# A change to a kernel

A Trainium2 kernel in raw Bass. Each change is traced through the code before it is run; then its result is given, and at the end why.

## The inputs

From the reference program:

~~~python
kernel_name = 'mk_decoder_postln_d1_seqx_r8_9449c5'
~~~

The reference program's inputs, by name, type and shape:

~~~text
x: float32 [32, 64, 128]
ctx_1024: float32 [32, 64, 128]
mask_BxS2_bf1: bool [32, 64]
L0_attn_beta: float32 [16]
L0_attn_Wq: float32 [128, 128]
L0_attn_bq: float32 [128]
L0_attn_Wk: float32 [128, 128]
L0_attn_bk: float32 [128]
L0_attn_Wv: float32 [128, 128]
L0_attn_bv: float32 [128]
L0_attn_Wo: float32 [128, 128]
L0_attn_bo: float32 [128]
L0_xattn_W_q: float32 [128, 128]
L0_xattn_W_kv: float32 [128, 256]
L0_xattn_W_c: float32 [128, 128]
L0_ffn_w_gate: float32 [128, 8]
L0_ffn_c_fc: float32 [8, 128, 384]
L0_ffn_c_proj: float32 [8, 192, 128]
~~~

## The kernel

This version passes the check below. Parts that the changes do not touch are left out, as marked.

~~~python
from contextlib import ExitStack
import numpy as np
import concourse.bass as bass
from concourse import mybir
ALU = mybir.AluOpType
ACT = mybir.ActivationFunctionType
AX = mybir.AxisListType
F32 = mybir.dt.float32
BF16 = mybir.dt.bfloat16
U32 = mybir.dt.uint32
U8 = mybir.dt.uint8
S, B, C = 32, 64, 128
N = S * B
H, D = 16, 8
T = 128
NT = N // T
CT = 4
CH = CT * T
NC = N // CH
G = 4
I = H // G
V9 = D + 1
E, K2, CAP = 8, 2, 512
F = 192
FR = F - 128
ROW = C + 2
EPS = 1e-5
POOL_HEADS, ACT_HEADS, DMA_HEADS = range(0, 7), range(7, 11), range(11, H)
YS = 6
POOL_SINES = 3
PAIR = [i ^ 1 for i in range(32)]
UNUSED = 1e6
K_ID, K_TRI, K_CAUSAL = 0, 128, 256
K_COSQ, K_SINQ, K_COSK, K_SINK = 288, 352, 416, 480
K_RANK, K_BASE, K_COEF, K_HEAD = 544, 552, 560, 564
K_COLS = K_HEAD + H
def constants():
    k = np.zeros((128, K_COLS), np.float32)
    k[:, K_ID:K_ID + 128] = np.eye(128)
    k[:, K_TRI:K_TRI + 128] = np.triu(np.ones((128, 128)), 1)
    s = np.arange(S)
    k[:, K_CAUSAL:K_CAUSAL + S] = (s[None, :] >= (np.arange(128) % S)[:, None])
    w = (1.0 / np.float32(10000.0) ** (np.arange(1, D + 1, 2, dtype=np.float32) / np.float32(D))).astype(np.float32)
    angle = np.arange(1, B + 1, dtype=np.float32)[None, :] * w[(np.arange(C) % D) // 2][:, None]
    sign = np.where(np.arange(C) % 2 == 0, -1.0, 1.0)[:, None]
    scale = 1.0 / np.sqrt(np.float64(D))
    k[:, K_COSQ:K_COSQ + B] = np.cos(angle) * scale
    k[:, K_SINQ:K_SINQ + B] = np.sin(angle) * sign * scale
    k[:, K_COSK:K_COSK + B] = np.cos(angle)
    k[:, K_SINK:K_SINK + B] = np.sin(angle) * sign
    k[:, K_RANK:K_RANK + E] = E - np.arange(E)
    k[:, K_BASE:K_BASE + E] = CAP * np.arange(E)
    rest = np.float64(-1e9)
    for r in range(3):
        bits = np.array([rest], np.float32).view(np.uint32) & np.uint32(0xFFFF0000)
        part = bits.view(np.float32)[0]
        k[r, K_COEF:K_COEF + 3] = (1.0, part, -part)
        rest -= np.float64(part)
    assert rest == 0
# ... lines 60 to 65 left out
def decoder_layer(nc, xT_d, ctxT_d, mask_d, cols_d, bv_d, w1_d, w2_d, wg_d, fc_d, proj_d, const_d, dest_d, blank_d, out):
    with ExitStack() as ctx:
        def sb(name, shape, dt=F32):
            return ctx.enter_context(nc.sbuf_tensor(name, shape, dt))
        def sem(name):
            return ctx.enter_context(nc.semaphore(name))
        slots_d = nc.dram_tensor("slots_d", (E * CAP, ROW), F32, kind="Internal").ap()
        picks_d = nc.dram_tensor("picks_d", (K2 * N, C), F32, kind="Internal").ap()
# ... lines 74 to 103 left out
        O = [sb(f"O{i}", [128, G, I, D]) for i in range(2)]
        OT = [sb(f"OT{i}", [128, T]) for i in range(2 * CT)]
        stats = sb("stats", [128, 3 * NT, 6])
        mv = sb("mv", [128, 3 * NT, 2])
        lnv = sb("lnv", [128, 3 * NT])
        r0 = sb("r0", [128, 3 * NT])
        r1 = sb("r1", [128, 3 * NT])
        rstd = sb("rstd", [128, 3 * NT])
        shift = sb("shift", [128, NT])
        mx2 = sb("mx2", [128, 2, H])
# ... lines 114 to 121 left out
        blank_sb, zero_sb = cosq[:, 0:4 * ROW], cosq[:, 5 * ROW:5 * ROW + 4 * C]
        qT2, kT2 = ([xT[:, (2 * n + i) * CH:(2 * n + i + 1) * CH] for i in range(2)] for n in range(2))
        ra, rb = xlin, ebuf
        SC = [soft[:, 4 + 2 * i:6 + 2 * i, :].rearrange("p a (h b) -> p (a h) b", b=B) for i in range(2)]
        PT = [work[:, 2 * i:2 * i + 2, :].rearrange("p a (h k s) -> p (a h) k s", k=2, s=S) for i in range(2)]
# ... lines 127 to 146 left out
        Y = [wide[i][:, 0:4, :].rearrange("p a (t c) -> p (a t) c", c=C) for i in range(2)]
        Z = wide[0][:, 4:8, :].rearrange("p a (t c) -> p (a t) c", c=C)
        R = wide[1][:, 4:8, :].rearrange("p a (t c) -> p (a t) c", c=C)
        PS = [ctx.enter_context(nc.psum_tensor(f"PS{i}", [128, 512], F32)) for i in range(3)]
        PSS = [ctx.enter_context(nc.psum_tensor(f"PSS{i}", [128, 2, 512], F32)) for i in range(2)]
        PS7 = ctx.enter_context(nc.psum_tensor("PS7", [128, 512], F32))
# ... lines 153 to 156 left out
        z_wide = [sem(f"z_wide{i}") for i in range(2)]
        z_small, z_cos, z_vb, z_vb1 = sem("z_small"), sem("z_cos"), sem("z_vb"), sem("z_vb1")
        init_d = sem("init_d")
        widened = [sem(f"widened{i}") for i in range(2)]
        wide_pool, wide_act = sem("wide_pool"), sem("wide_act")
        t_ready = sem("t_ready")
        rope_cos, rope_sin = sem("rope_cos"), sem("rope_sin")
        act_chain, dve_chain, pool_chain = sem("act_chain"), sem("dve_chain"), sem("pool_chain")
        sc_ready, xb_ready = sem("sc_ready"), sem("xb_ready")
        tabs_ready, rows_ready, ones_ready = sem("tabs_ready"), sem("rows_ready"), sem("ones_ready")
        pe_qk, pe_v1, pe_s1, pe_pv, pe_out, pe_t1 = (sem(n) for n in ("pe_qk", "pe_v1", "pe_s1", "pe_pv", "pe_out", "pe_t1"))
        sp_abs, sp_lin, sp_exp, sp_ln, sp_done = (sem(n) for n in ("sp_abs", "sp_lin", "sp_exp", "sp_ln", "sp_done"))
        p1_ready, v1_ready = sem("p1_ready"), sem("v1_ready")
        rden_ready, o_norm, o_ready = sem("rden_ready"), sem("o_norm"), sem("o_ready")
        max_ready = sem("max_ready")
        mv_ready, r0_ready, normed = sem("mv_ready"), sem("r0_ready"), sem("normed")
        x1T_ready = sem("x1T_ready")
        pe_rope, rope_mul, rope_done = sem("pe_rope"), sem("rope_mul"), sem("rope_done")
        pe_v2, v2_ready, pe_s2, sub_done, exp_done, pt_ready = (
            sem(n) for n in ("pe_v2", "v2_ready", "pe_s2", "sub_done", "exp_done", "pt_ready"))
        pe_t2, x2T_ready, pe_gate, gate_sub, gate_exp, mem_ready, pe_cum, slot_ready = (
            sem(n) for n in ("pe_t2", "x2T_ready", "pe_gate", "gate_sub", "gate_exp", "mem_ready", "pe_cum", "slot_ready"))
        scattered = sem("scattered")
        et_in = [sem(f"et_in{e}") for e in range(E)]
        pe_te, xeT_ready, pe_h, sil_ready, hid_ready, pe_y, ys_ready = (
            sem(n) for n in ("pe_te", "xeT_ready", "pe_h", "sil_ready", "hid_ready", "pe_y", "ys_ready"))
        picked = [sem(f"picked{e}") for e in range(E)]
        y_in = [sem(f"y_in{c}") for c in range(NC)]
        shift_ready = sem("shift_ready")
        y_sum, stored = sem("y_sum"), sem("stored")
        def col(a, b=None):
            return cst[:, a:(a + 1 if b is None else b)]
        ident = cst[:, K_ID:K_ID + 128]
        ROPES = [("k", 0), ("k", 1), ("q", 0), ("q", 1)] + [(w, c) for c in range(2, NC) for w in "kq"]
        def out_psum(t):
            return (PSS[1][:, 0, :] if t < NT else PS[0])[:, (t % CT) * 128:(t % CT) * 128 + 128]
        pv_psum = PS7[:, 0:I * G * V9]
        gate_psum = PS[1][:, (CT + 1) * E:(2 * CT + 1) * E]
        cum_psum = PS[1][:, 0:(CT + 1) * E]
        def scatter(pool, c):
            if c == 0:
                pool.wait_ge(init_d, 16 * 2 * E)
            pool.wait_ge(slot_ready, c + 1)
            pool.wait_ge(normed, NT + CT * (c + 1))
            for t in range(c * CT, (c + 1) * CT):
                for k in range(K2):
                    pool.indirect_dma_start(out=slots_d, out_offset=bass.IndirectOffsetOnAxis(ap=slot[:, t, k:k + 1], axis=0),
                                            in_=xrow[:, t, k, :], in_offset=None,
                                            bounds_check=E * CAP - 1, oob_is_err=False).then_inc(scattered, 16)
        def widened_dma(u):
            return 16 * len(DMA_HEADS) * (u // 2 + 1)
        def widen_wait(eng, u):
            if u < NC:
                eng.wait_ge(sp_done, 2 * u + 1)
            else:
                eng.wait_ge(rope_done, ROPES.index(("k", u - NC)) + 1)
            if 2 <= u < NC + 2:
                eng.wait_ge(pe_s1, CT * (u - 1))
            elif u >= NC + 2:
                eng.wait_ge(pe_s2, CT * (u - 1 - NC))
        def narrow(u):
            return (qT if u < NC else kT2)[u % 2]
        def widen_pool(pool, u):
            widen_wait(pool, u)
            for h in POOL_HEADS:
                ins = pool.tensor_scalar(wide[u % 2][:, h, :], narrow(u)[:, :], col(K_HEAD + h), 0.0, ALU.mult, ALU.add)
            ins.then_inc(wide_pool, 1)
        def widen_act(act, u):
            widen_wait(act, u)
            for h in ACT_HEADS:
                ins = act.activation(wide[u % 2][:, h, :], narrow(u)[:, :], ACT.Copy, scale=col(K_HEAD + h))
            ins.then_inc(wide_act, 1)
        def weigh(act, e):
            act.wait_ge(pe_y, e + 1)
            if e >= YS:
                act.wait_ge(picked[e - YS], 16 * CT)
            for j in range(CT):
                act.activation(ys[e % YS][:, j, :], PS7[:, j * C:(j + 1) * C], ACT.Copy,
                               scale=et[e][:, j, C + 1:C + 2]).then_inc(ys_ready, 1)
        def expert_psum(e):
            if e % 2:
                return PSS[1][:, 0, :], PSS[1][:, 1, :], PS[1][:, :]
            return PSS[0][:, 0, :], PSS[0][:, 1, :], PS[2][:, :]
        def routed(k):
            return [c for c in range(NC) if k == CT * c + (12 if c == NC - 2 else 13)]
        def by_s(ap):
            return ap[:, :].rearrange("p (s b) -> p s b", b=B)
        def rope_table(w, c, key_col, q_tab):
            if w == "k":
                return cst[:, None, key_col:key_col + B].to_broadcast([128, CH // B, B])
            return by_s(q_tab[:, c * CH:(c + 1) * CH])
        def rope_products(dve, n):
            w, c = ROPES[n]
            dve.wait_ge(pe_rope, n + 1)
            if ROPES[n] == ("q", 0):
                dve.wait_ge(tabs_ready, 2)
            if n >= 2:
                dve.wait_ge(rope_done, n - 1)
            dve.stream_shuffle(rb[n % 2][:, :], PS[1][:, :], PAIR).then_inc(rope_cos, 1)
            dve.tensor_tensor(by_s(ra[n % 2]), by_s(PS[1]), rope_table(w, c, K_COSK, cosq), ALU.mult).then_inc(rope_mul, 1)
            if n < POOL_SINES:
                dve.wait_ge(rope_cos, n + 1)
                dve.tensor_tensor(by_s(rb[n % 2]), by_s(rb[n % 2]), rope_table(w, c, K_SINK, sinq), ALU.mult).then_inc(rope_sin, 1)
        def due(k, off):
            return [(k - off) // CT] if k >= off and (k - off) % CT == 0 and (k - off) // CT < NC else []
        block = ctx.enter_context(nc.Block())
        @block.sync
        def _(sp):
            sp.dma_start(w1[:, :, :], w1_d.rearrange("p (a n) -> p a n", a=4)).then_inc(ld_w1, 16)
            for c in range(NC):
                sp.dma_start(xT[:, c * CH:(c + 1) * CH], xT_d[:, c * CH:(c + 1) * CH]).then_inc(ld_x[c], 16)
            sp.dma_start(ctxT[:, :], ctxT_d).then_inc(ld_ctx, 16)
            sp.dma_start(w2[:, :, :], w2_d.rearrange("p (a n) -> p a n", a=4)).then_inc(ld_w2, 16)
            def widen(u):
                widen_wait(sp, u)
                if u < 2:
                    sp.wait_ge(z_wide[u], 1)
                for h in DMA_HEADS:
                    sp.dma_start(wide[u % 2][D * h:D * h + D, h, :], narrow(u)[D * h:D * h + D, :]).then_inc(widened[u % 2], 16)
            for u in range(2 * NC):
                widen(u)
                if u == 0:
                    sp.dma_start(fc[:, :, :], fc_d.rearrange("p (e f) -> p e f", e=E)).then_inc(ld_fc, 16)
                    sp.dma_start(pj0[:, :, :], proj_d[:, 0:128, :].rearrange("e p n -> p e n")).then_inc(ld_pj, 16)
                    sp.wait_ge(z_small, 1)
                    sp.dma_start(pj1[64:128, :, :], proj_d[:, 128:F, :].rearrange("e p n -> p e n")).then_inc(ld_pj, 16)
                    sp.dma_start(wg[:, :], wg_d).then_inc(ld_wg, 16)
            sp.wait_ge(scattered, 16 * NT * K2)
            for e in range(E):
                sp.dma_start(et[e][:, :, :], slots_d[e * CAP:(e + 1) * CAP, :].rearrange("(p j) n -> p j n", j=CT)).then_inc(et_in[e], 16)
            for e in range(E):
                sp.wait_ge(picked[e], 16 * CT)
            for c in range(NC):
                for k in range(K2):
                    sp.dma_start(Y[k][:, c * CT:(c + 1) * CT, :],
                                 picks_d[k * N + c * CH:k * N + (c + 1) * CH, :].rearrange("(t p) n -> p t n", p=T)).then_inc(y_in[c], 16)
            out_v = out.rearrange("s b n -> (s b) n").rearrange("(t p) n -> p t n", p=T)
            for c in range(NC):
                sp.wait_ge(normed, 2 * NT + CT * (c + 1))
                sp.dma_start(out_v[:, c * CT:(c + 1) * CT, :], R[:, c * CT:(c + 1) * CT, :]).then_inc(stored, 16)
            sp.wait_ge(stored, 16 * NC)
        @block.gpsimd
        def _(pool):
            chain = [0]
            def link(ins):
                chain[0] += 1
                ins.then_inc(pool_chain, 1)
                pool.wait_ge(pool_chain, chain[0])
            first, last = DMA_HEADS[0], DMA_HEADS[-1] + 1
            pool.memset(wide[0][:, first:last, :], 0.0).then_inc(z_wide[0], 1)
            pool.wait_ge(ld_cst, 16)
            def softplus_rest(c):
                for r in range(2):
                    n = 2 * c + r
                    pool.wait_ge(sp_exp, n + 1)
                    pool.wait_ge(sp_done, n - 1)
                    link(pool.tensor_scalar(wbuf[r][:, :], ebuf[r][:, :], 1.0, 1.0, ALU.mult, ALU.add))
                    link(pool.tensor_scalar(wbuf[r][:, :], wbuf[r][:, :], -1.0, 1.0, ALU.mult, ALU.add))
                    pool.tensor_tensor(wbuf[r][:, :], ebuf[r][:, :], wbuf[r][:, :], ALU.add).then_inc(t_ready, 1)
            widen_pool(pool, 0)
            pool.memset(zero_sb[:, :], 0.0).then_inc(z_cos, 1)
            pool.memset(pj1[:, :, :], 0.0).then_inc(z_small, 1)
            pool.memset(wide[1][:, first:last, :], 0.0).then_inc(z_wide[1], 1)
            softplus_rest(1)
            widen_pool(pool, 1)
            pool.wait_ge(ld_cols, 16)
            for c in range(NC):
                pool.wait_ge(ld_x[c], 16)
            pool.tensor_scalar(xb[:, :], xT[:, :], cols[:, 3:4], 1.0, ALU.add, ALU.mult).then_inc(xb_ready, 1)
            softplus_rest(2)
            widen_pool(pool, 2)
            pool.wait_ge(ld_mask, 16)
            link(pool.tensor_scalar(maskf[:, :], mask8[:, :], 1.0, 0.0, ALU.mult, ALU.add))
            pool.tensor_scalar(mrow[:, :], maskf[:, :], col(K_COEF), 0.0, ALU.mult, ALU.add).then_inc(rows_ready, 1)
            pool.tensor_scalar(nrow[:, :], maskf[:, :], col(K_COEF + 2), col(K_COEF + 1), ALU.mult, ALU.add).then_inc(rows_ready, 1)
            softplus_rest(3)
            widen_pool(pool, 3)
            pool.wait_ge(init_d, 16 * 2 * E)
            m3 = maskf[:, :].rearrange("p (s b) -> p s b", b=B)
            for tab, k in ((cosq, K_COSQ), (sinq, K_SINQ)):
                pool.tensor_tensor(tab[:, :].rearrange("p (s b) -> p s b", b=B), m3,
                                   cst[:, None, k:k + B].to_broadcast([128, S, B]), ALU.mult).then_inc(tabs_ready, 1)
            def rope_sum(n):
                w, c = ROPES[n]
                if n >= POOL_SINES:
                    pool.wait_ge(rope_cos, n + 1)
                    pool.tensor_tensor(by_s(rb[n % 2]), by_s(rb[n % 2]), rope_table(w, c, K_SINK, sinq), ALU.mult).then_inc(rope_sin, 1)
                pool.wait_ge(rope_mul, n + 1)
                pool.wait_ge(rope_sin, n + 1)
                if c >= 2 and w == "k":
                    pool.wait_ge(widened[c % 2], widened_dma(NC + c - 2))
                    pool.wait_ge(wide_act, NC + c - 1)
                if c >= 2 and w == "q":
                    pool.wait_ge(pe_s2, CT * (c - 1))
                dst = kT2[c % 2] if w == "k" else qT2[c % 2]
                pool.tensor_tensor(dst[:, :], ra[n % 2][:, :], rb[n % 2][:, :], ALU.add).then_inc(rope_done, 1)
            for n, (w, c) in enumerate(ROPES):
                rope_sum(n)
                if w == "k":
                    widen_pool(pool, NC + c)
            for c in range(NC):
                scatter(pool, c)
            for e in range(E):
                for j in range(CT):
                    pool.wait_ge(ys_ready, CT * e + j + 1)
                    pool.indirect_dma_start(out=picks_d, out_offset=bass.IndirectOffsetOnAxis(ap=et[e][:, j, C:C + 1].bitcast(U32), axis=0),
                                            in_=ys[e % YS][:, j, :], in_offset=None,
                                            bounds_check=K2 * N - 1, oob_is_err=False).then_inc(picked[e], 16)
            for c in range(NC):
                pool.wait_ge(y_in[c], 32)
                pool.tensor_tensor(Z[:, c * CT:(c + 1) * CT, :], Y[0][:, c * CT:(c + 1) * CT, :], Y[1][:, c * CT:(c + 1) * CT, :], ALU.add).then_inc(y_sum, 1)
        @block.scalar
        def _(act):
            chain = [0]
            def link(ins):
                chain[0] += 1
                ins.then_inc(act_chain, 1)
                act.wait_ge(act_chain, chain[0])
            act.dma_start(cols[:, :], cols_d).then_inc(ld_cols, 16)
            act.dma_start(cst[:, :], const_d).then_inc(ld_cst, 16)
            act.dma_start(bvb[:, :], bv_d.to_broadcast([128, C])).then_inc(ld_bv, 16)
            act.dma_start(mask8[:, :], mask_d.to_broadcast([128, N])).then_inc(ld_mask, 16)
            act.dma_start(blank_sb[:, :], blank_d).then_inc(ld_blank, 16)
            act.dma_start(dest[:, :, :], dest_d.rearrange("p (t k) -> p t k", k=K2)).then_inc(ld_dest, 16)
            act.preload_act_table_set("natural_log_exp_and_others")
            act.wait_ge(ld_cols, 16)
# ... lines 383 to 387 left out
            def softplus(c, r):
                n = 2 * c + r
                act.wait_ge(pe_qk, n + 1)
                if c:
                    act.wait_ge(sp_done, n - 1)
                act.activation(ebuf[r][:, :], PS[r][:, :], ACT.Abs, scale=scol[:, 0:1], bias=scol[:, 1 + r:2 + r]).then_inc(sp_abs, 1)
                act.activation(xlin[r][:, :], PS[r][:, :], ACT.Identity, scale=scol[:, 0:1], bias=scol[:, 1 + r:2 + r]).then_inc(sp_lin, 1)
                act.wait_ge(sp_abs, n + 1)
                act.activation(ebuf[r][:, :], ebuf[r][:, :], ACT.Exp, scale=-1.0).then_inc(sp_exp, 1)
                act.wait_ge(sp_exp, n + 1)
                act.activation(lbuf[r][:, :], ebuf[r][:, :], ACT.Ln, bias=1.0).then_inc(sp_ln, 1)
            def v1_copy(t):
                c, i = divmod(t, CT)
                act.wait_ge(pe_v1, c + 1)
                if t == 0:
                    act.wait_ge(z_vb1, 2)
                if t >= 2:
                    act.wait_ge(pe_pv, t - 1)
                for g in range(G):
                    ps = slice(32 * g, 32 * g + 32)
                    ins = act.copy(Vb1[t % 2][ps, :, g, 0:D], PS[2][ps, i * C:(i + 1) * C].rearrange("p (h d) -> p h d", d=D))
                ins.then_inc(v1_ready, 1)
            def norm_start(c):
                a, b = c * CT, (c + 1) * CT
                act.wait_ge(mv_ready, b)
                act.wait_ge(ld_cst, 16)
                link(act.activation(lnv[:, a:b], mv[:, a:b, 1], ACT.Ln, bias=col(K_COEF + 3)))
                act.activation(r0[:, a:b], lnv[:, a:b], ACT.Exp, scale=-0.5).then_inc(r0_ready, 1)
            def apply_norm(c, src, dst):
                act.wait_ge(shift_ready, c + 1)
                for t in range(c * CT, (c + 1) * CT):
                    act.activation(dst(t), src(t), ACT.Identity, scale=rstd[:, t:t + 1],
                                   bias=shift[:, t % NT:t % NT + 1]).then_inc(normed, 1)
            def x1T_copy(c):
                act.wait_ge(pe_t1, CT * (c + 1))
                dst = x1T[:, :].rearrange("p (s b) -> p b s", b=B)[:, c * 4 * CT:(c + 1) * 4 * CT, :]
                act.copy(dst, PSS[1][:, 1, :].rearrange("p (b s) -> p b s", s=S)).then_inc(x1T_ready, 1)
            softplus(0, 0)
            softplus(0, 1)
            act.wait_ge(ld_cst, 16)
            widen_act(act, 0)
            for k in range(NT + 6):
                if k == 0:
                    softplus(1, 0)
                    softplus(1, 1)
                if k < NT:
                    v1_copy(k)
                if k == 1:
                    act.wait_ge(ld_blank, 16)
                    act.wait_ge(z_cos, 1)
                if 1 <= k <= CT:
                    for e in range(2 * k - 2, 2 * k):
                        rows = slice(e * CAP, (e + 1) * CAP)
                        act.dma_start(slots_d[rows, :].rearrange("(p j) n -> p (j n)", j=4), blank_sb[:, :]).then_inc(init_d, 16)
                        act.dma_start(picks_d[rows, :].rearrange("(p j) n -> p (j n)", j=4), zero_sb[:, :]).then_inc(init_d, 16)
                if k % CT == 2 and k // CT + 1 < NC:
                    widen_act(act, k // CT + 1)
                if k % CT == 3 and k // CT + 2 < NC:
                    softplus(k // CT + 2, 0)
                    softplus(k // CT + 2, 1)
# ... lines 448 to 471 left out
            def exp2(t):
                act.wait_ge(sub_done, t + 1)
                act.activation(SC[t % 2][:, :, :], SC[t % 2][:, :, :], ACT.Exp).then_inc(exp_done, 1)
            def x2T_copy(c):
                act.wait_ge(pe_t2, c + 1)
                if c:
                    act.wait_ge(pe_gate, c)
                act.copy(x2T[:, :], PS[0][:, :]).then_inc(x2T_ready, 1)
            def gate_exp_step(c):
                act.wait_ge(gate_sub, c + 1)
                act.activation(ge[:, :, :], gl[:, :, :], ACT.Exp).then_inc(gate_exp, 1)
            for k in range(NT + 9):
# ... lines 484 to 489 left out
                for c in due(k, 9):
                    norm_start(NC + c)
                if k > CT and k % CT == 1 and k // CT + 1 < NC:
                    widen_act(act, NC + k // CT + 1)
                if 1 <= k <= NT:
# ... lines 495 to 497 left out
            def xeT_copy(e):
                act.wait_ge(pe_te, e + 1)
                if e >= 2:
                    act.wait_ge(pe_h, e - 1)
                act.copy(xeT[e % 2][:, :], PS[0][:, :]).then_inc(xeT_ready, 1)
            def silu(e):
                act.wait_ge(pe_h, e + 1)
                if e >= 2:
                    act.wait_ge(hid_ready, e - 1)
                pa, pm = expert_psum(e)[0], expert_psum(e)[2]
                act.activation(sil[e % 2][:, 0, :], pa, ACT.Silu)
                act.activation(sil[e % 2][64:128, 1, :], pm[0:64, :], ACT.Silu).then_inc(sil_ready, 1)
# ... lines 510 to 525 left out
        def _(pe):
            def project1(c):
                pe.wait_ge(ld_x[c], 16)
                if c == 0:
                    pe.wait_ge(ld_w1, 16)
                for r in range(2):
                    if c:
                        pe.wait_ge(sp_lin, 2 * c - 1 + r)
                    pe.matmul(PS[r][:, :], w1[:, r, :], xT[:, c * CH:(c + 1) * CH], start=True, stop=True).then_inc(pe_qk, 1)
            def project_v1(c):
                if c == 0:
                    pe.wait_ge(ld_bv, 16)
                    pe.wait_ge(ld_cst, 16)
                else:
                    pe.wait_ge(v1_ready, CT * c)
                for i in range(CT):
                    t = c * CT + i
                    pe.matmul(PS[2][:, i * C:(i + 1) * C], ident, bvb[:, :], start=True, stop=False)
                    ins = pe.matmul(PS[2][:, i * C:(i + 1) * C], xT[:, t * T:(t + 1) * T], w1[:, 2, :], start=False, stop=True)
                ins.then_inc(pe_v1, 1)
            def scores1(t):
                c, i = divmod(t, CT)
                if i == 0:
                    pe.wait_ge(sp_done, 2 * c + 2)
                    pe.wait_ge(widened[c % 2], widened_dma(c))
                    pe.wait_ge(wide_pool, c + 1)
                    pe.wait_ge(wide_act, c + 1)
                if t >= 2:
                    pe.wait_ge(p1_ready, t - 1)
                for j in range(G):
                    a = i * T + j * S
                    ins = pe.matmul(PSS[0][32 * j:32 * j + 32, t % 2, :], kT[c % 2][:, a:a + S], wide[c % 2][:, :, a:a + S],
                                    start=True, stop=True)
                ins.then_inc(pe_s1, 1)
            def values1(t):
                pe.wait_ge(p1_ready, t + 1)
                pe.wait_ge(v1_ready, t + 1)
                if t:
                    pe.wait_ge(o_norm, t)
                for i in range(I):
                    for g in range(G):
                        h = I * g + i
                        ins = pe.matmul(pv_psum[32 * g:32 * g + 32, i * G * V9:(i + 1) * G * V9],
                                        P1[t % 2][:, h, :], Vb1[t % 2][:, h, :, :].rearrange("p g v -> p (g v)"), start=True, stop=True)
                ins.then_inc(pe_pv, 1)
            issued = {"rope": 0, "out": 0, "turn": 0, "gate": 0, "count": 0}
            def bank0_free():
                if issued["out"]:
                    pe.wait_ge(normed, NT + CT * issued["out"])
                if issued["turn"]:
                    pe.wait_ge(x2T_ready, issued["turn"])
            def bank1_free():
                pe.wait_ge(rope_mul, issued["rope"])
                pe.wait_ge(rope_cos, issued["rope"])
                if issued["gate"]:
                    pe.wait_ge(gate_sub, issued["gate"])
                if issued["count"]:
                    pe.wait_ge(slot_ready, issued["count"])
            def project_out(cc):
                layer, c = divmod(cc, NC)
                pe.wait_ge(o_ready, CT * (cc + 1))
                if cc == 0:
                    pe.wait_ge(xb_ready, 1)
                    pe.wait_ge(ld_cst, 16)
                if layer:
                    bank0_free()
                    issued["out"] += 1
                elif c:
                    pe.wait_ge(normed, CT * c)
                res = x1T if layer else xb
                for t in range(cc * CT, (cc + 1) * CT):
                    i = t - layer * NT
                    pe.matmul(out_psum(t), OT[t % (2 * CT)][:, :], w2[:, 3, :] if layer else w1[:, 3, :], start=True, stop=False)
                    ins = pe.matmul(out_psum(t), res[:, i * T:(i + 1) * T], ident, start=False, stop=True)
                ins.then_inc(pe_out, 1)
            def turn1(c):
                if c:
                    pe.wait_ge(x1T_ready, c)
                for i in range(CT):
                    pe.wait_ge(normed, c * CT + i + 1)
                    pe.transpose(PSS[1][:, 1, i * T:(i + 1) * T], x1n[c % 2][:, i, :], ident).then_inc(pe_t1, 1)
            def rope(n):
                w, c = ROPES[n]
                if n == 0:
                    pe.wait_ge(ld_w2, 16)
                    pe.wait_ge(ld_ctx, 16)
                    pe.wait_ge(sp_lin, 2 * NC)
                else:
                    bank1_free()
                issued["rope"] += 1
                if ROPES[n] == ("q", 0):
                    pe.wait_ge(x1T_ready, NC)
                src = (ctxT if w == "k" else x1T)[:, c * CH:(c + 1) * CH]
                pe.matmul(PS[1][:, :], w2[:, 1 if w == "k" else 0, :], src, start=True, stop=True).then_inc(pe_rope, 1)
            def values2_in(c):
                if c == 0:
                    pe.wait_ge(v1_ready, NT)
                else:
                    pe.wait_ge(v2_ready, CT * c)
                for i in range(CT):
                    t = c * CT + i
                    ins = pe.matmul(PS[2][:, i * C:(i + 1) * C], ctxT[:, t * T:(t + 1) * T], w2[:, 2, :], start=True, stop=True)
                ins.then_inc(pe_v2, 1)
            def scores2(t):
# ... lines 630 to 632 left out
                if i == 0:
                    pe.wait_ge(rope_done, ROPES.index(("q", c)) + 1)
                    pe.wait_ge(widened[c % 2], widened_dma(NC + c))
                    pe.wait_ge(wide_pool, NC + c + 1)
# ... lines 637 to 647 left out
                for half in range(2):
                    for b in range(2):
                        a = i * T + b * B
                        ins = pe.matmul(PSS[t % 2][64 * b:64 * b + 64, half, :], qT2[c % 2][:, a:a + B],
                                        wide[c % 2][:, half * 8:half * 8 + 8, a:a + B], start=False, stop=True)
                ins.then_inc(pe_s2, 1)
            def values2(t):
                pe.wait_ge(pt_ready, t + 1)
                pe.wait_ge(v2_ready, t + 1)
                if t:
                    pe.wait_ge(o_norm, NT + t)
                for i in range(I):
                    for k in range(2):
                        for g in range(G):
                            h = I * g + i
                            ins = pe.matmul(pv_psum[32 * g:32 * g + 32, i * G * V9:(i + 1) * G * V9], PT[t % 2][:, h, k, :],
                                            Vb2[t % 2][:, k, h, :, :].rearrange("p g v -> p (g v)"), start=(k == 0), stop=(k == 1))
                ins.then_inc(pe_pv, 1)
            def turn2(c):
                bank0_free()
                issued["turn"] += 1
                for i in range(CT):
                    t = c * CT + i
                    pe.wait_ge(normed, NT + t + 1)
                    ins = pe.transpose(PS[0][:, i * T:(i + 1) * T], xrow[:, t, 0, 0:C], ident)
                ins.then_inc(pe_t2, 1)
            def gate(c):
                if c == 0:
                    pe.wait_ge(ld_wg, 16)
                bank1_free()
                issued["gate"] += 1
                pe.wait_ge(x2T_ready, c + 1)
                for i in range(CT):
                    ins = pe.matmul(gate_psum[:, i * E:(i + 1) * E], x2T[:, i * T:(i + 1) * T], wg[:, :], start=True, stop=True)
                ins.then_inc(pe_gate, 1)
            def count(c):
                pe.wait_ge(mem_ready, c + 1)
                bank1_free()
                issued["count"] += 1
                if c == 0:
                    pe.wait_ge(ones_ready, 2)
                pe.matmul(cum_psum, tri[:, :], mem[:, :, :].rearrange("p t e -> p (t e)"), start=True, stop=True)
                for j in range(CT):
                    m = CT - j
                    ins = pe.matmul(cum_psum[:, (j + 1) * E:], ones[:, :], mem[:, j:j + 1, :].to_broadcast([128, m, E]),
                                    start=False, stop=True, skip_group_check=True)
                ins.then_inc(pe_cum, 1)
            project1(0)
            for k in range(NT + 6):
                if k < NT:
                    scores1(k)
                if k == 0:
                    project1(1)
                if 2 <= k <= NT + 1:
                    values1(k - 2)
                if k % CT == 3 and k // CT + 2 < NC:
                    project1(k // CT + 2)
                for c in due(k, 7):
                    project_out(c)
                if k % CT == 0 and k < NT:
                    project_v1(k // CT)
                if k == NT - 3:
                    rope(0)
                if k == NT:
                    rope(1)
                for c in due(k, 9):
                    turn1(c)
            rope(2)
            for k in range(NT + 11):
                if k < NT:
                    scores2(k)
                if k and k % CT == 0 and k // CT + 1 < NC:
                    rope(2 * (k // CT + 1))
                for c in due(k, 1):
                    values2_in(c)
                if k % CT == 2 and k // CT + 1 < NC:
                    rope(2 * (k // CT + 1) + 1)
                for c in due(k, 8):
                    project_out(NC + c)
                for c in due(k, 11):
                    turn2(c)
                for c in due(k, 12):
                    gate(c)
                for c in routed(k - 1):
                    count(c)
                if 3 <= k <= NT + 2:
                    values2(k - 3)
            def turn_rows(e):
                pe.wait_ge(et_in[e], 16)
                if e:
                    pe.wait_ge(xeT_ready, e)
                for j in range(CT):
                    ins = pe.transpose(PS[0][:, j * T:(j + 1) * T], et[e][:, j, 0:C], ident)
                ins.then_inc(pe_te, 1)
            def hidden(e):
                if e == 0:
                    pe.wait_ge(ld_fc, 16)
                pe.wait_ge(xeT_ready, e + 1)
                if e >= 2:
                    pe.wait_ge(hid_ready, e - 1)
                pa, pg, pm = expert_psum(e)
                x = xeT[e % 2][:, :]
                pe.matmul(pa, fc[:, e, 0:128], x, start=True, stop=True)
                pe.matmul(pg, fc[:, e, 128:256], x, start=True, stop=True)
                pe.matmul(pm[0:64, :], fc[:, e, 256:320], x, start=True, stop=True)
                pe.matmul(pm[64:128, :], fc[:, e, 320:384], x, start=True, stop=True).then_inc(pe_h, 1)
            def expert_out(e):
                if e == 0:
                    pe.wait_ge(ld_pj, 32)
                else:
                    pe.wait_ge(ys_ready, CT * e)
                pe.wait_ge(hid_ready, e + 1)
                for j in range(CT):
                    o = PS7[:, j * C:(j + 1) * C]
                    pe.matmul(o, hid[e % 2][:, 0, j * T:(j + 1) * T], pj0[:, e, :], start=True, stop=False)
                    ins = pe.matmul(o, hid[e % 2][:, 1, j * T:(j + 1) * T], pj1[:, e, :], start=False, stop=True)
                ins.then_inc(pe_y, 1)
# ... lines 765 to 774 left out
        def _(dve):
            chain = [0]
            def link(ins):
                chain[0] += 1
                ins.then_inc(dve_chain, 1)
                dve.wait_ge(dve_chain, chain[0])
# ... lines 781 to 792 left out
            def softplus(c, r):
                n = 2 * c + r
                dve.wait_ge(sp_ln, n + 1)
                dve.wait_ge(sp_lin, n + 1)
                link(dve.scalar_tensor_tensor(xlin[r][:, :], xlin[r][:, :], 0.0, lbuf[r][:, :], ALU.max, ALU.add))
                if c >= 2 and r == 0:
                    dve.wait_ge(widened[c % 2], widened_dma(c - 2))
                    dve.wait_ge(wide_pool, c - 1)
                    dve.wait_ge(wide_act, c - 1)
                if c >= 2 and r == 1:
                    dve.wait_ge(pe_s1, CT * (c - 1))
                if c:
                    dve.wait_ge(t_ready, n - 1)
                else:
                    link(dve.tensor_scalar(wbuf[r][:, :], ebuf[r][:, :], 1.0, -1.0, ALU.add, ALU.add))
                    link(dve.tensor_tensor(wbuf[r][:, :], ebuf[r][:, :], wbuf[r][:, :], ALU.subtract))
                dst = (qT if r == 0 else kT)[c % 2]
                dve.tensor_tensor(dst[:, :], xlin[r][:, :], wbuf[r][:, :], ALU.add).then_inc(sp_done, 1)
            def causal(t):
                dve.wait_ge(pe_s1, t + 1)
                if t == 0:
                    dve.wait_ge(ld_cst, 16)
                if t >= 2:
                    dve.wait_ge(pe_pv, t - 1)
                dve.tensor_tensor(P1[t % 2][:, :, :], PSS[0][:, t % 2, :].rearrange("p (h s) -> p h s", s=S),
                                  cst[:, None, K_CAUSAL:K_CAUSAL + S].to_broadcast([128, H, S]), ALU.mult).then_inc(p1_ready, 1)
            pv = pv_psum.rearrange("p (i g v) -> p i g v", i=I, g=G)
            def weight_sums(t):
                dve.wait_ge(pe_pv, t + 1)
                dve.reciprocal(rden[:, t % 2, :, :], pv[:, :, :, D]).then_inc(rden_ready, 1)
            def divide(t):
                dve.wait_ge(rden_ready, t + 1)
                dve.tensor_tensor(O[t % 2][:, :, :, :].rearrange("p g i d -> p i g d"), pv[:, :, :, 0:D],
                                  rden[:, t % 2, :, :, None].to_broadcast([128, I, G, D]), ALU.mult).then_inc(o_norm, 1)
            def turn_out(t):
                dve.wait_ge(o_norm, t + 1)
                if t >= 2 * CT:
                    dve.wait_ge(pe_out, t // CT - 1)
                dve.transpose(OT[t % (2 * CT)][:, :], O[t % 2][:, :, :, :].rearrange("p g i d -> p (g i d)")).then_inc(o_ready, 1)
            def moments(c, src):
                for t in range(c * CT, (c + 1) * CT):
                    ins = dve.bn_stats(stats[:, t, :], src(t))
                link(ins)
                for t in range(c * CT, (c + 1) * CT):
                    dve.bn_aggr(mv[:, t, :], stats[:, t, :]).then_inc(mv_ready, 1)
            def moments_out(c):
                dve.wait_ge(pe_out, c + 1)
                moments(c, out_psum)
            def newton(c):
                a, b = c * CT, (c + 1) * CT
                dve.wait_ge(r0_ready, c + 1)
                link(dve.tensor_tensor(r1[:, a:b], r0[:, a:b], r0[:, a:b], ALU.mult))
                link(dve.scalar_tensor_tensor(r1[:, a:b], mv[:, a:b, 1], EPS, r1[:, a:b], ALU.add, ALU.mult))
                link(dve.tensor_scalar(r1[:, a:b], r1[:, a:b], -0.5, 1.5, ALU.mult, ALU.add))
                link(dve.tensor_tensor(rstd[:, a:b], r1[:, a:b], r0[:, a:b], ALU.mult))
            def newton_shift(c):
                newton(c)
                a, b = c * CT, (c + 1) * CT
                dve.scalar_tensor_tensor(shift[:, a % NT:a % NT + CT], mv[:, a:b, 0], -1.0, rstd[:, a:b],
                                         ALU.mult, ALU.mult).then_inc(shift_ready, 1)
            softplus(0, 0)
            softplus(0, 1)
            for k in range(NT + 5):
                if 3 <= k <= NT + 2:
                    weight_sums(k - 3)
                    divide(k - 3)
                    turn_out(k - 3)
                if k < NT:
                    causal(k)
                if k % CT == 1 and k // CT + 1 < NC:
                    softplus(k // CT + 1, 0)
                    softplus(k // CT + 1, 1)
                for c in due(k, 7):
                    moments_out(c)
                if k == 2:
                    dve.memset(ones[:, :], 1.0).then_inc(ones_ready, 1)
                    dve.tensor_copy(tri[:, :], cst[:, K_TRI:K_TRI + 128]).then_inc(ones_ready, 1)
                for c in due(k, 8):
                    newton_shift(c)
                if k == NT - 2:
                    rope_products(dve, 0)
                if k == NT + 2:
                    rope_products(dve, 1)
            def scores_of(t):
                return PSS[t % 2][:, :, :].rearrange("p a (h b) -> p (a h) b", b=B)
            def maxima(t):
                dve.wait_ge(pe_s2, t + 1)
                dve.tensor_reduce(mx2[:, t % 2, :], scores_of(t), AX.X, ALU.max).then_inc(max_ready, 1)
            def subtract(t):
                dve.wait_ge(max_ready, t + 1)
                if t >= 2:
                    dve.wait_ge(pt_ready, t - 1)
                dve.tensor_tensor(SC[t % 2][:, :, :], scores_of(t), mx2[:, t % 2, :, None].to_broadcast([128, H, B]),
                                  ALU.subtract).then_inc(sub_done, 1)
            def turn_probs(t):
                dve.wait_ge(exp_done, t + 1)
                if t >= 2:
                    dve.wait_ge(pe_pv, NT + t - 1)
                dve.transpose(PT[t % 2][:, :, :, :].rearrange("p h k s -> p (h k s)"), SC[t % 2][:, :, :].rearrange("p h b -> p (h b)")).then_inc(pt_ready, 1)
            def route_a(c):
                dve.wait_ge(pe_gate, c + 1)
                p = gate_psum.rearrange("p (t e) -> p t e", e=E)
                link(dve.tensor_reduce(g1[:, :], p, AX.X, ALU.max))
                dve.tensor_tensor(gl[:, :, :], p, g1[:, :, None].to_broadcast([128, CT, E]), ALU.subtract).then_inc(gate_sub, 1)
            def route_b(c):
                dve.wait_ge(gate_exp, c + 1)
                link(dve.tensor_reduce(g1[:, :], ge[:, :, :], AX.X, ALU.add))
                link(dve.reciprocal(g1[:, :], g1[:, :]))
                link(dve.tensor_tensor(gs[:, :, :], ge[:, :, :], g1[:, :, None].to_broadcast([128, CT, E]), ALU.mult))
                rank = cst[:, None, K_RANK:K_RANK + E].to_broadcast([128, CT, E])
                for k in range(K2):
                    link(dve.tensor_reduce(gm[:, k, :], gs[:, :, :], AX.X, ALU.max))
                    link(dve.tensor_tensor(gt[:, :, :], gs[:, :, :], gm[:, k, :, None].to_broadcast([128, CT, E]), ALU.is_equal))
                    link(dve.tensor_tensor(gt[:, :, :], gt[:, :, :], rank, ALU.mult))
                    link(dve.tensor_reduce(g1[:, :], gt[:, :, :], AX.X, ALU.max))
                    link(dve.tensor_tensor(pick[:, k, :, :], rank, g1[:, :, None].to_broadcast([128, CT, E]), ALU.is_equal))
                    if k == 0:
                        link(dve.scalar_tensor_tensor(gs[:, :, :], pick[:, 0, :, :], -2.0, gs[:, :, :], ALU.mult, ALU.add))
                if c:
                    dve.wait_ge(pe_cum, c)
                dve.tensor_tensor(mem[:, 0:CT, :], pick[:, 0, :, :], pick[:, 1, :, :], ALU.add).then_inc(mem_ready, 1)
                dve.tensor_copy(xrow[:, c * CT:(c + 1) * CT, :, C + 1].rearrange("p t k -> p k t"), gm[:, :, :])
            def route_c(c):
                dve.wait_ge(pe_cum, c + 1)
                cum = cum_psum.rearrange("p (t e) -> p t e", e=E)
                base = cst[:, None, K_BASE:K_BASE + E].to_broadcast([128, CT, E])
                link(dve.tensor_tensor(pos[:, :, :], cum[:, 0:CT, :], carry[c % 2][:, None, :].to_broadcast([128, CT, E]), ALU.add))
                link(dve.tensor_scalar(over[:, :, :], pos[:, :, :], float(CAP), UNUSED, ALU.is_ge, ALU.mult))
                dve.tensor_tensor(carry[(c + 1) % 2][:, :], cum[:, CT, :], carry[c % 2][:, :], ALU.add)
                link(dve.tensor_tensor(pos[:, :, :], pos[:, :, :], base, ALU.add))
                link(dve.tensor_tensor(pos[:, :, :], pos[:, :, :], over[:, :, :], ALU.add))
                link(dve.tensor_tensor(pp[:, :, :, :], pos[:, None, :, :].to_broadcast([128, K2, CT, E]), pick[:, :, :, :], ALU.mult))
                link(dve.tensor_reduce(psel[:, :, :], pp[:, :, :, :], AX.X, ALU.add))
                dve.tensor_copy(slot[:, c * CT:(c + 1) * CT, :].rearrange("p t k -> p k t"), psel[:, :, :]).then_inc(slot_ready, 1)
            rope_products(dve, 2)
            dve.wait_ge(ld_dest, 16)
            dve.tensor_copy(xrow[:, :, :, C].bitcast(U32), dest[:, :, :])
            for k in range(NT + 11):
# ... lines 931 to 942 left out
                if k < NT:
                    subtract(k)
                for c in due(k, 9):
                    newton_shift(NC + c)
                if k and k % CT == 0 and k // CT + 1 < NC:
                    rope_products(dve, 2 * (k // CT + 1))
                if k % CT == 2 and k // CT + 1 < NC:
                    rope_products(dve, 2 * (k // CT + 1) + 1)
                for c in routed(k - 1):
                    route_c(c)
                for c in due(k, 12):
                    route_a(c)
                for c in routed(k):
                    route_b(c)
            dve.wait_ge(pe_pv, 2 * NT)
            for i in range(2):
                link(dve.memset(hid[i][0:64, 1, :], 0.0))
            for e in range(E):
                pa, pg, pm = expert_psum(e)
                dve.wait_ge(sil_ready, e + 1)
                if e >= 2:
                    dve.wait_ge(pe_y, e - 1)
                dve.tensor_tensor(hid[e % 2][:, 0, :], sil[e % 2][:, 0, :], pg, ALU.mult)
                dve.tensor_tensor(hid[e % 2][64:128, 1, :], sil[e % 2][64:128, 1, :], pm[64:128, :], ALU.mult).then_inc(hid_ready, 1)
            for c in range(NC + 1):
                if c < NC:
                    dve.wait_ge(y_sum, c + 1)
                    a, b = c * CT, (c + 1) * CT
                    link(dve.tensor_tensor(Z[:, a:b, :], Z[:, a:b, :], xrow[:, a:b, 0, 0:C], ALU.add))
                    moments(2 * NC + c, lambda t: Z[:, t - 2 * NT, :])
                if c:
                    newton_shift(2 * NC + c - 1)
def _lay_out(i):
    f = lambda n: np.asarray(i[n])
    wq, wkv = f("L0_xattn_W_q"), f("L0_xattn_W_kv")
    wk, wv = wkv[:, :C], wkv[:, C:]
    fc = f("L0_ffn_c_fc")
    fc = np.concatenate([fc[:, :, 0:128], fc[:, :, F:F + 128], fc[:, :, 128:F], fc[:, :, F + 128:]], axis=2)
    k, dest, blank = constants()
    return {
        "xT": np.ascontiguousarray(f("x").transpose(2, 1, 0).reshape(C, N)),
        "ctxT": np.ascontiguousarray(f("ctx_1024").transpose(2, 0, 1).reshape(C, N)),
        "mask": np.ascontiguousarray(f("mask_BxS2_bf1").reshape(1, N)).view(np.uint8),
        "cols": np.stack([np.repeat(f("L0_attn_beta"), D), f("L0_attn_bq"), f("L0_attn_bk"), f("L0_attn_bo")], axis=1),
        "bv": f("L0_attn_bv").reshape(1, C),
        "w1": np.concatenate([f(n).T for n in ("L0_attn_Wq", "L0_attn_Wk", "L0_attn_Wv", "L0_attn_Wo")], axis=1),
        "w2": np.concatenate([wq, wk, wv, f("L0_xattn_W_c")], axis=1),
        "wg": f("L0_ffn_w_gate"),
        "fc": np.ascontiguousarray(fc.transpose(1, 0, 2).reshape(C, E * 2 * F)),
        "proj": f("L0_ffn_c_proj"),
        "consts": k, "dest": dest, "blank": blank,
    }
def kernel(**inputs):
    import concourse.bacc as bacc
    from concourse.bass_utils import run_bass_kernel_spmd
    nc = bacc.Bacc("TRN2", target_bir_lowering=False, num_devices=1)
    arrays, args = {}, []
    for name, a in _lay_out(inputs).items():
        a = np.ascontiguousarray(a)
        arrays[f"in_{name}"] = a
        args.append(nc.dram_tensor(f"in_{name}", a.shape, mybir.dt.from_np(a.dtype), kind="ExternalInput").ap())
    out = nc.dram_tensor("out_0", (S, B, C), F32, kind="ExternalOutput").ap()
# ... lines 1005 to 1008 left out
~~~

## The check

Each version is built for the chip and then run in the instruction-level simulator with its race detector on. The run must end, and the outputs must be finite and agree with the reference within bounds. A version can fail by a data race, a semaphore race, a deadlock, NaN or inf, wrong values, a read of memory that it has not written, or a refusal by the build. The simulator fills memory that was never written with NaN and refuses most reads of bytes that still belong to an earlier tile.

## Change 1, to the kernel above

~~~diff
--- before.py
+++ after.py
@@ -28,6 +28,7 @@
 POOL_HEADS, ACT_HEADS, DMA_HEADS = range(0, 7), range(7, 11), range(11, H)
 YS = 6
 POOL_SINES = 3
+DVE_SUM = 2
 PAIR = [i ^ 1 for i in range(32)]
 UNUSED = 1e6
 K_ID, K_TRI, K_CAUSAL = 0, 128, 256
@@ -257,6 +258,9 @@
             if n < POOL_SINES:
                 dve.wait_ge(rope_cos, n + 1)
                 dve.tensor_tensor(by_s(rb[n % 2]), by_s(rb[n % 2]), rope_table(w, c, K_SINK, sinq), ALU.mult).then_inc(rope_sin, 1)
+            if n == DVE_SUM:
+                dve.wait_ge(rope_sin, n + 1)
+                dve.tensor_tensor(qT2[c % 2][:, :], ra[n % 2][:, :], rb[n % 2][:, :], ALU.add).then_inc(rope_done, 1)
         def due(k, off):
             return [(k - off) // CT] if k >= off and (k - off) % CT == 0 and (k - off) // CT < NC else []
         block = ctx.enter_context(nc.Block())
@@ -338,6 +342,8 @@
                                    cst[:, None, k:k + B].to_broadcast([128, S, B]), ALU.mult).then_inc(tabs_ready, 1)
             def rope_sum(n):
                 w, c = ROPES[n]
+                if n == DVE_SUM + 1:
+                    pool.wait_ge(rope_done, n)
                 if n >= POOL_SINES:
                     pool.wait_ge(rope_cos, n + 1)
                     pool.tensor_tensor(by_s(rb[n % 2]), by_s(rb[n % 2]), rope_table(w, c, K_SINK, sinq), ALU.mult).then_inc(rope_sin, 1)
@@ -351,7 +357,8 @@
                 dst = kT2[c % 2] if w == "k" else qT2[c % 2]
                 pool.tensor_tensor(dst[:, :], ra[n % 2][:, :], rb[n % 2][:, :], ALU.add).then_inc(rope_done, 1)
             for n, (w, c) in enumerate(ROPES):
-                rope_sum(n)
+                if n != DVE_SUM:
+                    rope_sum(n)
                 if w == "k":
                     widen_pool(pool, NC + c)
             for c in range(NC):
@@ -415,7 +422,7 @@
                 act.activation(r0[:, a:b], lnv[:, a:b], ACT.Exp, scale=-0.5).then_inc(r0_ready, 1)
             def apply_norm(c, src, dst):
                 act.wait_ge(shift_ready, c + 1)
-                for t in range(c * CT, (c + 1) * CT):
+                for t in range(c * CT, (c + 1) * CT - (CT // 2 if c == 3 * NC - 1 else 0)):
                     act.activation(dst(t), src(t), ACT.Identity, scale=rstd[:, t:t + 1],
                                    bias=shift[:, t % NT:t % NT + 1]).then_inc(normed, 1)
             def x1T_copy(c):
@@ -698,10 +705,10 @@
                     scores1(k)
                 if k == 0:
                     project1(1)
+                if k % CT == 2 and k // CT + 2 < NC:
+                    project1(k // CT + 2)
                 if 2 <= k <= NT + 1:
                     values1(k - 2)
-                if k % CT == 3 and k // CT + 2 < NC:
-                    project1(k // CT + 2)
                 for c in due(k, 7):
                     project_out(c)
                 if k % CT == 0 and k < NT:
@@ -861,6 +868,7 @@
                     causal(k)
                 if k % CT == 1 and k // CT + 1 < NC:
                     softplus(k // CT + 1, 0)
+                if k % CT == 2 and k // CT + 1 < NC:
                     softplus(k // CT + 1, 1)
                 for c in due(k, 7):
                     moments_out(c)
@@ -972,6 +980,10 @@
                     moments(2 * NC + c, lambda t: Z[:, t - 2 * NT, :])
                 if c:
                     newton_shift(2 * NC + c - 1)
+            dve.wait_ge(shift_ready, 3 * NC)
+            for t in range(NT - CT // 2, NT):
+                dve.tensor_scalar(R[:, t, :], Z[:, t, :], mv[:, 2 * NT + t, 0:1], rstd[:, 2 * NT + t:2 * NT + t + 1],
+                                  ALU.subtract, ALU.mult).then_inc(normed, 1)
 def _lay_out(i):
     f = lambda n: np.asarray(i[n])
     wq, wkv = f("L0_xattn_W_q"), f("L0_xattn_W_kv")
~~~

### Trace

1. Hunks in order.
 - `DVE_SUM = 2` is a new constant.
 - `rope_products` gains a sum for n = 2 on the Vector engine. It reads `ra[0]`, `rb[0]`, writes `qT2[0]` and increments `rope_done`.
 - `rope_sum` at n = 3 gains a `rope_done` wait on Pool.
 - The Pool loop skips n = 2.
 - `apply_norm` for c = 11 covers two tiles instead of four.
 - `project1(k // CT + 2)` moves on PE from k % 4 = 3 after `values1` to k % 4 = 2 before it. It touches `PS[0]`, `PS[1]` and `pe_qk`.
 - Vector's `softplus(., 1)` moves from k % 4 = 1 to k % 4 = 2.
 - At the tail, Vector writes `R` tiles 14 and 15 and increments `normed`.

2. Constants: N = 2048, NT = 16, CT = 4, NC = 4, CH = 512. `ROPES` is k0, k1, q0, q1, k2, q2, k3, q3, so n = 2 is ("q", 0) and `qT2[c % 2]` is the right target. `ra` and `rb` at n % 2 = 0 are `xlin[0]` and `ebuf[0]`.

3. Does the new sum read finished data? Vector issues the shuffle, the cosine product with `rope_mul`, the sine product (n < `POOL_SINES`) with `rope_sin`, then `dve.wait_ge(rope_sin, n + 1)`. The Trainium skill's Vector page warns that the engine's drain does not make a read-after-write safe and that a semaphore does. Its PSUM page states the Vector queue is strict FIFO. The wait is on the sine product, the last of the three, so both `rb[0]` and the earlier `ra[0]` are complete. The sum's operands are equal-shaped fp32 SBUF tensors.

4. Is `qT2[0]` (`xT[:, 0:512]`) free of readers? Its old readers are `project1`, `project_v1` and Pool's `xb`. PE issues rope(2) after those matmuls and after `pe.wait_ge(x1T_ready, NC)`; `project_out(0)` waited on `xb_ready`. Vector waits on `pe_rope >= 3`. All of those reads are ordered ahead. The reader, `scores2(0)`, waits on `rope_done >= 3`.

5. Who increments `rope_done`, and in what order? Previously Pool made every increment. Now n = 0 and 1 come from Pool, 2 from Vector, 3 onward from Pool. The 3-after-2 order holds: Pool waits `rope_done >= 3` at n = 3, and `rope_mul >= 4` comes from a Vector instruction issued after the sum. The other side is 2-after-1. Vector's waits at n = 2 are `pe_rope >= 3`, `tabs_ready >= 2`, `rope_done >= 1` (n - 1), `rope_cos >= 3` and `rope_sin >= 3`. None of them names Pool's second increment.

6. Can another printed chain supply that order? PE's rope(2) calls `bank1_free`, which waits `rope_mul >= 2` and `rope_cos >= 2`, both from Vector, and then `x1T_ready >= 4`. Pool's order is rope_sum(0), `widen_pool(pool, 4)`, rope_sum(1). `tabs_ready` precedes all of it. The ACT instructions with `widen_act` for units 4 and 5 stand in lines left out. Unit 5 waits on `rope_done >= 2`; if it came before the last `x1T_copy`, it would carry the order. That cannot be seen, and the printed lines give no edge.

7. What would the missing edge cost? Unit 5's `widen_wait` is `rope_done >= 2`, on SP, Pool and ACT. With n = 0 and n = 2 counted but not n = 1, it passes before `kT2[1]` is written. Vector's own n = 3 wait, `rope_done >= 2`, could likewise be met by n = 0 and n = 2, and then overwrite `ra[1]` while Pool still sums it. In time Pool's second sum finishes well ahead, but a wait of 2 that either increment can meet is a semaphore race.

8. PE move of `project1`. At k = 2, `project1(2)` waits `sp_lin` 3 and 4. Those come from ACT's `softplus(1, .)` at its k = 0, which needs `pe_qk` 3 and 4 (`project1(1)` at PE k = 0) and `sp_done` 1 and 2 (Vector's prologue). At k = 6, `project1(3)` waits `sp_lin` 5 and 6, from ACT k = 3. That needs `pe_qk` 5 and 6 (PE k = 2) and `sp_done` 3 and 4 (Vector k = 1 and k = 2). ACT's `v1_copy(3)` before it needs `pe_pv >= 2`, which is `values1(1)` at PE k = 3. No cycle forms. `PS[r]` is still released by `sp_lin`, which follows Abs on ACT.

9. Vector's moved `softplus(., 1)`. At k = 2, `causal(2)` precedes it and waits `pe_s1 >= 3` and `pe_pv >= 1`. `values1(0)` sits after `project1(2)` at PE k = 2, and that does not depend on Vector k = 2. The softplus waits `t_ready >= 2`, from Pool's `softplus_rest(1)`, which needs `sp_done >= 2`. `scores1(4)` needs `sp_done >= 4`, supplied here. At k = 6, n = 5 needs `t_ready >= 4` and `pe_s1 >= 4`. At k = 10, n = 7 needs `pe_s1 >= 8`, and `scores1(12)` waits for its increment to 8. The rope at k = 14 follows. The move closes without deadlock.

10. Tail arithmetic. Vector computes (Z - mean) * rstd with `mv[:, 46/47, 0:1]` and `rstd` at the same indices. ACT computed scale * Z + shift with shift = -mean * rstd: the same value. Both pointer scalars are fp32. `dve.wait_ge(shift_ready, 3 * NC)` covers the linked `rstd` and `mv`. `Z` was linked before its moments. `R` tiles 14 and 15 are written by Vector alone, since ACT stops after t = 45.

11. Order of the `normed` increments. ACT now supplies 46 in all and Vector 2. SP waits 36, 40, 44, 48; the last needs every increment. Can the two from Vector help meet 44 while ACT is still in c = 10? They follow `newton(11)`, which waits `r0_ready >= 12` from ACT's `norm_start(11)`. If ACT runs `norm_start(11)` ahead of `apply_norm(10)`, 42 from ACT plus 2 from Vector meets 44 early, and SP would send `R` tiles 10 and 11 unwritten. If `apply_norm(10)` comes first, ACT's FIFO order covers it. Those ACT lines are left out. Vector itself issues `moments(2 * NC + c, ...)` before `newton_shift(2 * NC + c - 1)`, which permits either arrangement, and no printed wait on `normed` stands before Vector's increments.

12. Weighing. The moved softplus and projection close, the arithmetic and shapes are legal, and nothing unwritten is read on printed evidence. Two semaphores gain a second incrementing engine without a wait for the preceding count: `rope_done` (Vector waits 1 where count 2 is due) and `normed` (no wait for 44). The `rope_done` case is met first. Either could be rescued only by ACT order in lines left out. The forecast is a semaphore race, with real doubt because of those lines.

Verdict before the run: it fails with a semaphore race (chance of passing: 42 in 100).

### Result

The version failed with a semaphore race.

~~~text
SemaphoreRace: DVE (I-3206) increments semaphore 161:rope_done from 2 to 3 and is not ordered after SP (I-100)'s wait for it >= 2, which can be met by Pool (I-265) (incremented it to 2) and also by this update: on hardware the wait may pass after either.
~~~

## Trying a fix

Steps 5 to 7 found this: DVE's new sum raises `rope_done` from 2 to 3 unordered after SP's wait for 2 or Pool's increment to 2. A wait before the sum must supply Pool's count. Step 11's `normed` needs the same, at 44.

~~~diff
--- before.py
+++ after.py
@@ -260,4 +260,5 @@
                 dve.tensor_tensor(by_s(rb[n % 2]), by_s(rb[n % 2]), rope_table(w, c, K_SINK, sinq), ALU.mult).then_inc(rope_sin, 1)
             if n == DVE_SUM:
+                dve.wait_ge(rope_done, n)
                 dve.wait_ge(rope_sin, n + 1)
                 dve.tensor_tensor(qT2[c % 2][:, :], ra[n % 2][:, :], rb[n % 2][:, :], ALU.add).then_inc(rope_done, 1)
@@ -982,4 +983,5 @@
                     newton_shift(2 * NC + c - 1)
             dve.wait_ge(shift_ready, 3 * NC)
+            dve.wait_ge(normed, 3 * NT - CT)
             for t in range(NT - CT // 2, NT):
                 dve.tensor_scalar(R[:, t, :], Z[:, t, :], mv[:, 2 * NT + t, 0:1], rstd[:, 2 * NT + t:2 * NT + t + 1],
~~~

Vector's third `rope_done` increment now follows both of Pool's, which need only products 0 and 1, so no cycle forms. At the tail, 44 comes from ACT alone and needs `shift_ready` 11, already issued; the two Vector increments can then help only the wait for 48, which needs all. The remaining risk is a hidden fault in the moved softplus or projection, or in left-out ACT lines. Chance of passing: 85 in 100.

The patched version passed the check.

The pass confirms the `rope_done` wait; the version was not run on a chip. The `normed` wait rests on left-out ACT lines, as step 11 did, and was not tested alone. "Vector's third" is Vector's only increment, the semaphore's third. "need only products 0 and 1" omits `widen_pool(pool, 4)`, before Pool's second sum. The fault is cured; Vector's sum can no longer overlap Pool's second, nor can its tail tiles overlap `apply_norm(10)`.

## Why change 1 failed

An increment that a wait for at least a count did not count is safe when it is ordered after the wait, or after the increments that the wait counted. The message names the first missing order and, by saying that either update may meet the wait, implies that the second is missing too. The passing run bears out that the second is enough.

In the passing kernel every `rope_done` increment came from `rope_sum` on Pool, in queue order, so 2 always meant that `kT2[1]` was summed.

Whether a chip is harmed is unclear: if Pool's second sum can lag Vector's, SP copies stale `kT2[1]`, and the printed lines show no edge against it.

The trace in hindsight. Step 5 and the first part of step 7 decided it, and these hold: Vector waits for 1 at n = 2, and unit 5's wait for 2 can be met by either increment.

Step 6 looked for an edge after Pool's second increment in left-out ACT lines. The failing check settles that those lines do not supply it, and the patched version supplies it with a printed wait. Step 7's timing remark is a guess.

Step 7 is false where it lets Vector overwrite `ra[1]` at n = 3 while Pool still sums it. Vector first waits for `pe_rope >= 4`, and PE issues rope(3) behind the wait of `scores2(0)` for `rope_done >= 3`. That count needs Pool's second sum, since Pool's later increments come behind it.

Step 11 also rested on left-out lines. Its `normed` fault was never reported, and the patched version added a wait for it in the same run, so the fault is neither confirmed nor refuted. The moves of steps 8 and 9 stay in the patched version, which passed.

To carry over. When one increment of a counting semaphore moves to a second engine, list every wait on lower counts, on all engines, and check that the moved increment is ordered after each of them or after the increments that they count; ordering the next increment behind it is not enough.
